# Edge-loop accumulation of the graph layer: choice of the running-sum source per item, with the related SBUF tables and layout

A Trainium2 kernel in raw Bass, reviewed for correctness before it was run.

## The reference

~~~python
import numpy as np
import jax
import jax.numpy as jnp
def _softmax(x, axis=-1):
    return jax.nn.softmax(x, axis=axis)
def _gelu(x):
    return jax.nn.gelu(x, approximate=True)
def _silu(x):
    return jax.nn.silu(x)
def _sigmoid(x):
    return jax.nn.sigmoid(x)
def _layernorm(x, axis=-1, eps=1e-05):
    m = jnp.mean(x, axis=axis, keepdims=True)
    v = jnp.var(x, axis=axis, keepdims=True)
    return (x - m) / jnp.sqrt(v + eps)
def _scatter_add(tgt, idx, src, axis=0):
    return tgt.at[idx].add(src)
def _segment_sum(src, seg, n):
    return jax.ops.segment_sum(src, seg, n)
kernel_name = 'mk_gnn_ffn_d1_gnn_r8_88466e'
def setup_inputs(seed: int=0):
    np.random.seed(seed)
    _w = jnp.asarray
    def _rec_inputs():
        import jax
        import jax.numpy as jnp
        _gk = jax.random.key(seed)
        x = -8.776e-05 + 1 * jax.random.normal(jax.random.fold_in(_gk, 1), (6250, 256), jnp.float32)
        _s = jax.random.randint(jax.random.fold_in(_gk, 2), (50000,), 0, 6250, jnp.int32)
        _d = jax.random.randint(jax.random.fold_in(_gk, 3), (50000,), 0, 6250, jnp.int32)
        _loop = jnp.arange(6250, dtype=jnp.int32)
        src = jnp.concatenate([_s, _d, _loop])
        dst = jnp.concatenate([_d, _s, _loop])
        _o = jnp.argsort(dst, stable=True)
        src = src[_o]
        dst = dst[_o]
        edge_attr_256 = 2.93046e-05 + 1.00006 * jax.random.normal(jax.random.fold_in(_gk, 11), (106250, 256), jnp.float32)
        return (x, src, dst, edge_attr_256)
    x, src, dst, edge_attr_256 = _rec_inputs()
    def _L0_gnn_setup():
        import jax, jax.numpy as jnp
        import numpy as np
        N, E, D = (2500, 40000, 256)
        H, C = (8, 32)
        key = jax.random.key(seed)
        ks = jax.random.split(key, 12)
        s = 1.0 / np.sqrt(D)
        return {'x': jax.random.normal(ks[0], (N, D), jnp.float32), 'edge_index': jax.random.randint(ks[1], (2, E), 0, N, jnp.int64), 'edge_attr': jax.random.normal(ks[2], (E, D), jnp.float32), 'Wq': jax.random.normal(ks[3], (D, H * C), jnp.float32) * s, 'bq': jnp.zeros((H * C,), jnp.float32), 'Wk': jax.random.normal(ks[4], (D, H * C), jnp.float32) * s, 'bk': jnp.zeros((H * C,), jnp.float32), 'Wv': jax.random.normal(ks[5], (D, H * C), jnp.float32) * s, 'bv': jnp.zeros((H * C,), jnp.float32), 'We': jax.random.normal(ks[6], (D, H * C), jnp.float32) * s, 'Ws': jax.random.normal(ks[7], (D, H * C), jnp.float32) * s, 'bs': jnp.zeros((H * C,), jnp.float32)}
    _L0_gnn_all = _L0_gnn_setup()
    _L0_gnn_in = {k: v for k, v in _L0_gnn_all.items() if k in ('Wq', 'bq', 'Wk', 'bk', 'Wv', 'bv', 'We', 'Ws', 'bs')}
    del _L0_gnn_all
    def _L0_ffn_setup():
        import jax, jax.numpy as jnp
        import numpy as np
        D_MODEL = 256
        EXPERT_DIM = 512
        NUM_EXPERTS = 8
        TOP_K = 2
        SEQ_LEN = 256
        BATCH = 2
        key = jax.random.key(seed)
        ks = jax.random.split(key, 8)
        s = 0.02
        x = jax.random.normal(ks[0], (SEQ_LEN, BATCH, D_MODEL), dtype=jnp.float32)
        Wg = jax.random.normal(ks[1], (D_MODEL, NUM_EXPERTS), dtype=jnp.float32) * s
        bg = jax.random.normal(ks[2], (NUM_EXPERTS,), dtype=jnp.float32) * s
        bias = jnp.zeros((NUM_EXPERTS,), dtype=jnp.float32)
        W1 = jax.random.normal(ks[3], (NUM_EXPERTS, D_MODEL, EXPERT_DIM), dtype=jnp.float32) * s
        b1 = jax.random.normal(ks[4], (NUM_EXPERTS, EXPERT_DIM), dtype=jnp.float32) * s
        W2 = jax.random.normal(ks[5], (NUM_EXPERTS, EXPERT_DIM, D_MODEL), dtype=jnp.float32) * s
        b2 = jax.random.normal(ks[6], (NUM_EXPERTS, D_MODEL), dtype=jnp.float32) * s
        return {'x': x, 'Wg': Wg, 'bg': bg, 'bias': bias, 'W1': W1, 'b1': b1, 'W2': W2, 'b2': b2}
    _L0_ffn_all = _L0_ffn_setup()
    _L0_ffn_in = {k: v for k, v in _L0_ffn_all.items() if k in ('Wg', 'bg', 'bias', 'W1', 'b1', 'W2', 'b2')}
    del _L0_ffn_all
    return {'x': x, 'src': src, 'dst': dst, 'edge_attr_256': edge_attr_256, 'L0_gnn_Wq': _L0_gnn_in['Wq'], 'L0_gnn_bq': _L0_gnn_in['bq'], 'L0_gnn_Wk': _L0_gnn_in['Wk'], 'L0_gnn_bk': _L0_gnn_in['bk'], 'L0_gnn_Wv': _L0_gnn_in['Wv'], 'L0_gnn_bv': _L0_gnn_in['bv'], 'L0_gnn_We': _L0_gnn_in['We'], 'L0_gnn_Ws': _L0_gnn_in['Ws'], 'L0_gnn_bs': _L0_gnn_in['bs'], 'L0_ffn_Wg': _L0_ffn_in['Wg'], 'L0_ffn_bg': _L0_ffn_in['bg'], 'L0_ffn_bias': _L0_ffn_in['bias'], 'L0_ffn_W1': _L0_ffn_in['W1'], 'L0_ffn_b1': _L0_ffn_in['b1'], 'L0_ffn_W2': _L0_ffn_in['W2'], 'L0_ffn_b2': _L0_ffn_in['b2']}
def reference(x, src, dst, edge_attr_256, L0_gnn_Wq, L0_gnn_bq, L0_gnn_Wk, L0_gnn_bk, L0_gnn_Wv, L0_gnn_bv, L0_gnn_We, L0_gnn_Ws, L0_gnn_bs, L0_ffn_Wg, L0_ffn_bg, L0_ffn_bias, L0_ffn_W1, L0_ffn_b1, L0_ffn_W2, L0_ffn_b2):
    import jax
    import jax.numpy as jnp
    def _L0_gnn_ref(x, edge_index, edge_attr, Wq, bq, Wk, bk, Wv, bv, We, Ws, bs):
        import jax, jax.numpy as jnp
        import numpy as np
        N, E, D = (2500, 40000, 256)
        H, C = (8, 32)
        n = x.shape[0]
        src, dst = (edge_index[0], edge_index[1])
        q = (x @ Wq + bq).reshape(n, H, C)
        k = (x @ Wk + bk).reshape(n, H, C)
        v = (x @ Wv + bv).reshape(n, H, C)
        e = (edge_attr @ We).reshape(-1, H, C)
        kj = k[src] + e
        alpha = jnp.einsum('ehc,ehc->eh', q[dst], kj) / jnp.sqrt(jnp.float32(C))
        amax = jax.ops.segment_max(alpha, dst, num_segments=n)
        ea = jnp.exp(alpha - amax[dst])
        denom = jax.ops.segment_sum(ea, dst, num_segments=n)
        alpha = ea / (denom[dst] + 1e-16)
        msg = (v[src] + e) * alpha[:, :, None]
        out = jax.ops.segment_sum(msg, dst, num_segments=n)
        out = out.reshape(n, H * C) + (x @ Ws + bs)
        return out
    def _L0_ffn_ref(x, Wg, bg, bias, W1, b1, W2, b2):
        import jax, jax.numpy as jnp
        import numpy as np
        D_MODEL = 256
        EXPERT_DIM = 512
        NUM_EXPERTS = 8
        TOP_K = 2
        SEQ_LEN = 256
        BATCH = 2
        x_flat = x.reshape(-1, D_MODEL)
        gate_logits = x_flat @ Wg + bg + bias
        topk_vals, topk_idx = jax.lax.top_k(gate_logits, TOP_K)
        topk_w = jax.nn.softmax(topk_vals, axis=-1)
        combine = (jax.nn.one_hot(topk_idx, NUM_EXPERTS, dtype=x.dtype) * topk_w[..., None]).sum(axis=1)
        h = jax.nn.relu(jnp.einsum('td,edh->teh', x_flat, W1) + b1)
        y = jnp.einsum('teh,ehd->ted', h, W2) + b2
        out = jnp.einsum('ted,te->td', y, combine)
        return out.reshape(x.shape)
    edge_index = jnp.stack([src, dst])
    x = x + _L0_gnn_ref(_layernorm(x, axis=-1), edge_index, edge_attr_256, L0_gnn_Wq, L0_gnn_bq, L0_gnn_Wk, L0_gnn_bk, L0_gnn_Wv, L0_gnn_bv, L0_gnn_We, L0_gnn_Ws, L0_gnn_bs)
    x = x + _L0_ffn_ref(_layernorm(x, axis=-1)[None], L0_ffn_Wg, L0_ffn_bg, L0_ffn_bias, L0_ffn_W1, L0_ffn_b1, L0_ffn_W2, L0_ffn_b2)[0]
    return x
_drawn_inputs = setup_inputs
def setup_inputs(seed=0):
    import zlib
    import numpy as np
    out = dict(_drawn_inputs(seed))
    spreads = {'L0_gnn_bq': (0.0, 0.1),
     'L0_gnn_bk': (0.0, 2.0),
     'L0_gnn_bv': (0.0, 0.1),
     'L0_gnn_bs': (0.0, 0.1),
     'L0_ffn_bias': (0.0, 0.27)}
    factors = {'L0_ffn_bg': 6.558, 'L0_ffn_b1': 21.366, 'L0_ffn_b2': 6.105}
    for name, (base, spread) in spreads.items():
        noise = np.random.default_rng([zlib.crc32(name.encode()), seed]).standard_normal(out[name].shape)
        drawn = base * np.exp(spread * noise) if base else spread * noise
        out[name] = jnp.asarray(drawn.astype(out[name].dtype))
    for name, factor in factors.items():
        out[name] = (out[name] * factor).astype(out[name].dtype)
    return out
~~~

## The kernel before

This version passed the check below.

Parts that the change does not touch are left out, as marked.

~~~python
import math
from contextlib import ExitStack
import concourse.bass as bass
from concourse import mybir
F32 = mybir.dt.float32
I32 = mybir.dt.int32
BF16 = mybir.dt.bfloat16
F32R = mybir.dt.float32r
ALU = mybir.AluOpType
ACT = mybir.ActivationFunctionType
AX_X = mybir.AxisListType.X
P = 128
H = 8
CH = 16
SEL = 4
BIG = 2.0 ** 100
PAD_DST = 1 << 20
LN_EPS = 1e-5
N_KV = 4
N_A = 4
N_W = 4
TOP = 2
def ceil_div(a, b):
    return -(-a // b)
def gnn_ffn(nc, x, src, dst, edge_attr, Wq, bq, Wk, bk, Wv, bv, We, Ws, bs, Wg, bg, gbias, W1, b1, W2, b2, out):
    N, D = x.shape
    E = edge_attr.shape[0]
    C = D // H
    KD = D // P
    NT = ceil_div(N, P)
    ET = ceil_div(E, P)
    NTAIL = N - (NT - 1) * P
    ETAIL = E - (ET - 1) * P
    NR = NT * P
    NCH = ceil_div(NT + ET - 1, CH)
    NCH += 1 - NCH % 2
    IT = NCH * CH
    IB = ceil_div(IT, P)
    RB = ceil_div(ET, P)
    SCALE = float(C) ** -0.5
    UW = D + H
    SLOT = UW + D
    NE, _, F = W1.shape
    KF = F // P
    NBK = (NR + NE * (P - 1)) // P
    NB = TOP * NBK
    assert D == 2 * P and H * C == D and 0 < ETAIL < P and NT < P
    with ExitStack() as ctx:
        def sb(name, shape, dt=F32, c=ctx):
            return c.enter_context(nc.sbuf_tensor(name, shape, dt))
        def sem(name, c=ctx):
            return c.enter_context(nc.semaphore(name))
        def counters(c, **credits):
            sems = {n: sem(n, c) for n in credits}
            def at(name, i):
                return i + (credits[name] + 1)
            def grant(eng, *names):
                for n in names:
                    eng.sem_inc(sems[n], credits[n])
            return sems, at, grant
        def dram(name, shape, dt=F32):
            return nc.dram_tensor(name, shape, dt, kind="Internal").ap()
        src_rows = dram("src_rows", (ET, P), I32)
        sel_rows = dram("sel_rows", (ET, P), I32)
        run_rows = dram("run_rows", (ET, P), I32)
        run_table = dram("run_table", (IT, P))
        reset_table = dram("reset_table", (IT, P))
        loc_table = dram("loc_table", (NCH * CH // SEL, SEL * P), BF16)
        tab_table = dram("tab_table", (P, NCH * 3 * CH))
        vk_table = dram("vk_table", (NR, 2 * D))
        skip_table = dram("skip_table", (NR, D))
        xn_table = dram("xn_table", (NR, D + TOP))
        ident = sb("ident", [P, P])
        ones = sb("ones", [P, P])
        iota_free = sb("iota_free", [P, P])
        iota_part = sb("iota_part", [P, 1])
        item_rows = sb("item_rows", [P, IT], I32)
        item_node_tile = item_rows[0:1, :]
        item_row = item_rows[32:33, :]
        chunk_tile = sb("chunk_tile", [P, NCH])
        take_i = sb("take_i", [P, NB], I32)
        put_i = sb("put_i", [P, NB], I32)
        block_expert_rows = sb("block_expert_rows", [1, NB], I32)
        block_expert = block_expert_rows[0:1, :]
        with ExitStack() as first_use:
            q_slots = sb("q_slots", [P, NT + 2, SLOT], F32R, first_use)
        node_slots = sb("node_slots", [P, NT + 2, SLOT])
        q_first, q_second = [q_slots[:, 1:NT + 2, k * D:(k + 1) * D] for k in range(2)]
        q_moving = [q_slots[:, :, :].rearrange("p j w -> p (j w)")[:, SLOT + k * D:] for k in range(2)]
        x_sb = node_slots[:, 1:NT + 1, D:2 * D]
        sums_flat = node_slots[:, :, :].rearrange("p j w -> p (j w)")
        values, counts = node_slots[:, 0:NT, 0:D], node_slots[:, 0:NT, D:UW]
        x1 = node_slots[:, 0:NT, UW:SLOT]
        xn2 = values
        def flat(ap):
            return ap.rearrange("p j d -> p (j d)")
        c_soft = ctx.enter_context(ExitStack())
        nident = sb("nident", [P, P], F32, c_soft)
        head_off = sb("head_off", [P, 1], F32, c_soft)
        carried = sb("carried", [P, NCH], F32, c_soft)
        same_tile = sb("same_tile", [P, IT], F32, c_soft)
        N_TAB = 4
        NLOC = CH // SEL
        we_sb = sb("we_sb", [P, KD, D], F32, c_soft)
        a_ring = sb("a_ring", [P, N_A, D], F32, c_soft)
        loc_c = [sb(f"loc_c{i}", [P, SEL * P], BF16, c_soft) for i in range(NLOC)]
        tab_c = sb("tab_c", [P, N_TAB, 3, CH], F32, c_soft)
        run_c = [sb(f"run_c{i}", [P, P], F32, c_soft) for i in range(2)]
        resets = [sb(f"resets{i}", [P, P + 1], F32, c_soft) for i in range(2)]
        we_loaded = sem("we_loaded", c_soft)
        a_loaded = [sem(f"a_loaded{i}", c_soft) for i in range(N_A)]
        run_loaded = [sem(f"run_loaded{i}", c_soft) for i in range(2)]
        reset_loaded = [sem(f"reset_loaded{i}", c_soft) for i in range(2)]
        loc_loaded = [sem(f"loc_loaded{i}", c_soft) for i in range(NLOC)]
        tab_loaded = [sem(f"tab_loaded{i}", c_soft) for i in range(N_TAB)]
        c_w4 = ctx.enter_context(ExitStack())
        w4 = sb("w4", [P, KD, 4 * D], F32, c_w4)
        b4 = sb("b4", [P, 4 * D], F32, c_w4)
        tab = sb("tab", [P, NCH, 3, CH], F32, c_w4)
        src_idx, dst_loc, mask = tab[:, :, 0, :].bitcast(I32), tab[:, :, 1, :], tab[:, :, 2, :]
        with ExitStack() as c1:
            def sb1(name, shape, dt=F32):
                return sb(name, shape, dt, c1)
            def ps1(name, shape):
                return c1.enter_context(nc.psum_tensor(name, shape, F32))
            assert IB <= RB and IT <= 1024
            dst_sb = sb1("dst_sb", [P, RB, P], I32)
            reset_f = dst_sb[:, 0:IB, :].bitcast(F32)
            lasts = sb1("lasts", [P, RB])
            thr_i = sb1("thr_i", [P, NT], I32)
            thr = sb1("thr", [P, NT])
            below = sb1("below", [P, NT, RB])
            below_n = sb1("below_n", [P, NT])
            step_at = sb1("step_at", [NT, 1])
            ii_i = sb1("ii_i", [P, IT], I32)
            ii = ii_i[:, :].bitcast(F32)
            ip_i = sb1("ip_i", [P, IB], I32)
            ip = sb1("ip", [P, IB])
            if_i = sb1("if_i", [P, P], I32)
            pp_i = sb1("pp_i", [P, 1], I32)
            head_i = sb1("head_i", [P, 1], I32)
            stepped = sb1("stepped", [NT, IT])
            node_tile_rep = sb1("node_tile_rep", [P, IT])
            t_rep = sb1("t_rep", [P, IT])
            t_item = sb1("t_item", [P, IB])
            t_idx = sb1("t_idx", [P, IB], I32)
            pad_dst = sb1("pad_dst", [1, P], I32)
            pad_src = sb1("pad_src", [1, P], I32)
            pad_run = sb1("pad_run", [1, P], I32)
            last_dst = sb1("last_dst", [1, 1], I32)
            run_g, src_g, sel_g = [sb1(f"{n}_g", [P, IB, P], I32) for n in ("run", "src", "sel")]
            run_f, src_f, loc_f = [g[:, :, :].bitcast(F32) for g in (run_g, src_g, sel_g)]
            m_lo = t_rep[:, :].rearrange("p (c i) -> p c i", i=CH)
            m_hi = ii.rearrange("p (c i) -> p c i", i=CH)
            loc_b = sb1("loc_b", [P, IB, P], BF16)
# ... lines 156 to 165 left out
            NXN = 3
# ... lines 167 to 183 left out
            BELOW, STEPPED = 1, 2
            counts_summed = sem("counts_summed", c1)
            STEP_AT, ITEMS, TILES = 1, 2, 3
# ... lines 187 to 189 left out
            RUNS, INDEX, LOCS, MASK = 1, 2, 3, 4
# ... lines 191 to 194 left out
            tail_zeroed = sem("tail_zeroed", c1)
            first_cleared = sem("first_cleared", c1)
            w_loaded = sem("w_loaded", c1)
            SG = 7
            assert NT % SG == 0
            NGR = NT // SG
# ... lines 201 to 209 left out
            IH = IT // 2
            assert IH <= 512
            nf = IT // P
            n_last = IT - nf * P
            FLOATS, LOCALS, TURNS, MASKS = 2, 4, 8, 8 + IB + 1
            RUNS_OUT, LOCS_OUT, TAB_OUT = 4, 9, MASKS + 4
            assert TAB_OUT < NT - 6
            def rows_in(b, total=IT):
                return min(P, total - b * P)
            block = c1.enter_context(nc.Block())
            @block.sync
            def _(sp):
# ... lines 222 to 246 left out
                def to_table(table, tile):
                    sp.dma_start(table[0:nf * P, :].rearrange("(b p) e -> p b e", p=P), tile[:, 0:nf, :]).then_inc(tables_written, 16)
                    if n_last:
                        sp.dma_start(table[nf * P:IT, :], tile[0:n_last, nf, :]).then_inc(tables_written, 16)
                def edge_loop_inputs():
                    sp.dma_start(we_sb[:, :, :], We.rearrange("(k p) n -> p k n", p=P)).then_inc(we_loaded, 16)
                    for i in range(N_A):
                        row = sp.value_load(item_row[0:1, i:i + 1], min_val=0, max_val=E - P)
                        sp.dma_start(a_ring[:, i, :], edge_attr[bass.ds(row, P), :]).then_inc(a_loaded[i], 16)
                    sp.wait_ge(tables_written, 16 * (1 + 3 * (2 if n_last else 1)))
                    sp.dma_start(tab_c[:, 0, :, :].rearrange("p t i -> p (t i)"), tab_table[:, 0:3 * CH]).then_inc(tab_loaded[0], 16)
                    sp.dma_start(run_c[0][:, :], run_table[0:CH, :][:, None, :].to_broadcast([CH, H, P])).then_inc(run_loaded[0], 16)
# ... lines 259 to 276 left out
                    sp.wait_ge(s["kv_out_ready"], at("kv_out_ready", j))
                    sp.dma_start(vk_table[j * P:(j + 1) * P, :], kv_out[par][:, :]).then_inc(stored[par], 16)
                    sp.wait_ge(s["skip_out_ready"], at("skip_out_ready", j))
                    sp.dma_start(skip_table[j * P:(j + 1) * P, :], skip_out[par][:, :]).then_inc(stored[par], 16)
                sp.wait_ge(stored[0], 16 + 32 * ceil_div(NT, 2))
                sp.wait_ge(stored[1], 16 + 32 * (NT // 2))
                sp.wait_ge(tables_written, 16 * (1 + 3 * (2 if n_last else 1)))
            @block.gpsimd
            def _(pool):
                g = nc.gpsimd
                grant(pool, "q_second_ready")
                g.memset(node_slots[:, 0, 0:UW], 0.0).then_inc(first_cleared, 1)
                g.memset(pad_src[:, :], 0).then_inc(pads_set, 1)
                g.memset(pad_dst[:, :], PAD_DST).then_inc(pads_set, 1)
                pool.wait_ge(last_loaded, 16)
                g.tensor_copy(pad_run[:, :], last_dst[:, :].to_broadcast([1, P])).then_inc(pads_set, 1)
                g.iota(if_i[:, :], [[1, P]], base=0, channel_multiplier=0).then_inc(iotas, 1)
                g.iota(pp_i[:, :], [[1, 1]], base=0, channel_multiplier=1).then_inc(iotas, 1)
                g.iota(thr_i[:, :], [[P, NT]], base=P, channel_multiplier=0).then_inc(iotas, 1)
                g.iota(ii_i[:, :], [[1, IT]], base=0, channel_multiplier=0).then_inc(iotas, 1)
                g.iota(ip_i[:, :], [[P, IB]], base=0, channel_multiplier=1).then_inc(iotas, 1)
                for got in (run_g, src_g, sel_g):
                    g.memset(got[:, nf:IB, :], 0).then_inc(iotas, 1)
                pool.wait_ge(iotas, 8)
                pool.wait_ge(rows_written, 16 * 9)
                pool.wait_ge(t_idx_ready, 2)
                for rows, got, got_sem in ((run_rows, run_g, gathered[0]), (src_rows, src_g, gathered[1]),
                                           (sel_rows, sel_g, gathered[2])):
                    for b in range(IB):
                        n = rows_in(b)
                        g.indirect_dma_start(
                            out=got[0:n, b, :], out_offset=None, in_=rows,
                            in_offset=bass.IndirectOffsetOnAxis(ap=t_idx[0:n, b:b + 1], axis=0)).then_inc(got_sem, 16)
                def resets():
                    pool.wait_ge(tables_ready, RUNS)
                    g.memset(reset_f[:, :, 0:1], 0.0).then_inc(resets_ready, 1)
                    g.tensor_tensor(reset_f[:, :, 1:P], run_f[:, :, 1:P], run_f[:, :, 0:P - 1], ALU.subtract).then_inc(resets_ready, 1)
                def second_part(j):
                    pool.wait_ge(s["q_first_ready"], at("q_first_ready", j))
                    pool.wait_ge(s["skip_out_ready"], at("skip_out_ready", j))
                    g.tensor_tensor(q_second[:, j, :], q_full[j % 2][:, :], q_first[:, j, :].bitcast(F32), ALU.subtract
                                    ).then_inc(s["q_second_ready"], 1)
                for j in range(NT):
                    second_part(j)
                    if j == RUNS_OUT - 1:
                        resets()
                pool.wait_ge(first_cleared, 1)
            @block.scalar
            def _(act):
                grant(act, "xnT_ready")
                def root(g):
                    act.wait_ge(s["var_ready"], at("var_ready", g))
                    nc.scalar.activation(sd[:, g * SG:(g + 1) * SG], vp[:, g * SG:(g + 1) * SG], ACT.Sqrt).then_inc(s["sd_ready"], 1)
                def tile(j):
                    act.wait_ge(s["xn_turned"], at("xn_turned", j))
                    act.wait_ge(s["projected"], at("projected", j - 2))
                    nc.scalar.copy(xnT[j % 2][:, :], ps_t[j % 2][:, 0:D]).then_inc(s["xnT_ready"], 1)
                def first_part(j):
                    act.wait_ge(s["q_out"], at("q_out", j))
# ... lines 336 to 393 left out
            def _(dve):
# ... lines 395 to 410 left out
                then(v.tensor_copy(iota_part[:, :], pp_i[:, :]))
                v.tensor_scalar(ident[:, :], iota_free[:, :], iota_part[:, 0:1], None, ALU.is_equal)
                nb = full // P
                dve.wait_ge(dst_loaded, 16 * (2 if nb else 1))
                if nb:
                    v.tensor_copy(lasts[:, 0:nb], dst_sb[:, 0:nb, P - 1])
# ... lines 417 to 420 left out
                dve.wait_ge(counts_summed, STEP_AT)
                then(v.tensor_scalar(step_at[:, :], ps_small[0:NT, 0:1], float(ET - 1), iota_part[0:NT, 0:1], ALU.min, ALU.add))
                v.tensor_scalar(stepped[:, :], ii[0:NT, :], step_at[:, 0:1], None, ALU.is_gt).then_inc(steps_ready, 1)
                v.memset(nt_back[:, :], 0.0)
                v.tensor_copy(head_off[:, :], head_i[:, :])
                dve.wait_ge(counts_summed, ITEMS)
                sizes = [(0, nf, P)] + ([(nf, IB, n_last)] if n_last else [])
                for a, b, n in sizes:
                    then(v.tensor_tensor(t_item[0:n, a:b], ip[0:n, a:b], ps_small[0:n, 8 + a:8 + b], ALU.subtract))
                for a, b, n in sizes:
                    v.tensor_scalar(t_idx[0:n, a:b], t_item[0:n, a:b], float(ET - 1), None, ALU.min).then_inc(t_idx_ready, 1)
                if not n_last:
                    dve.sem_inc(t_idx_ready, 1)
                for a, b, n in sizes:
                    then(v.tensor_scalar(nt_back[0:n, a:b], ps_small[0:n, 8 + a:8 + b], -float(P), None, ALU.mult))
                then(v.tensor_scalar(head_off[:, :], head_off[:, :], BIG / H, None, ALU.mult))
                dve.wait_ge(counts_summed, TILES)
                v.tensor_copy(node_tile_rep[:, 0:IH], ps_rep[0][:, 0:IH])
                then(v.tensor_copy(node_tile_rep[:, IH:IT], ps_rep[1][:, 0:IH]))
                v.tensor_copy(item_node_tile, node_tile_rep[0:1, :])
                v.tensor_copy(chunk_tile[:, :], node_tile_rep[:, 0:IT:CH])
                then(v.tensor_tensor(t_rep[:, :], ii, node_tile_rep[:, :], ALU.subtract))
                then(v.tensor_scalar(t_rep[:, :], t_rep[:, :], float(P), float(E - P), ALU.mult, ALU.min))
                then(v.tensor_copy(item_row, t_rep[32:33, :]))
                then(v.memset(q_slots[:, NT + 1, 0:2 * D].bitcast(F32), 0.0))
                v.memset(same_tile[:, 0:1], 0.0)
                then(v.tensor_tensor(same_tile[:, 1:IT], node_tile_rep[:, 1:IT], node_tile_rep[:, 0:IT - 1], ALU.is_equal))
                def floats(step):
                    if step == 0:
                        dve.wait_ge(gathered[0], 16 * IB)
                        v.tensor_scalar(run_f, run_g[:, :, :], BIG, None, ALU.mult).then_inc(tables_ready, 1)
                    else:
                        dve.wait_ge(gathered[1], 16 * IB)
                        v.tensor_copy(src_f, src_g[:, :, :])
                def locals_(step):
                    if step == 0:
                        dve.wait_ge(gathered[2], 16 * IB)
                        then(v.tensor_copy(loc_f, sel_g[:, :, :]))
                    elif step == 1:
# ... lines 460 to 462 left out
                    elif step == 2:
                        then(v.tensor_scalar(loc_f, loc_f, float(P), None, ALU.min))
                        dve.sem_inc(tables_ready, 1)
                    else:
                        v.tensor_copy(loc_b[:, :, :], loc_f).then_inc(tables_ready, 1)
                def columns(b):
                    n = rows_in(b)
                    m = ps_m[b % 2]
                    dve.wait_ge(turned, b + 1)
                    some = slice(b * P // CH, (b * P + n) // CH)
                    v.tensor_copy(src_idx[:, some, :], m[:, 0:n].rearrange("p (c i) -> p c i", i=CH))
                    v.tensor_copy(first_run[:, some], m[:, P:P + n:CH])
                    v.tensor_copy(last_run[:, some], m[:, 2 * P + CH - 1:2 * P + n:CH])
                    v.tensor_copy(dst_loc[:, some, :], m[:, 3 * P:3 * P + n].rearrange("p (c i) -> p c i", i=CH)).then_inc(turned_copied, 1)
                def masks(step):
                    if step == 0:
                        dve.wait_ge(turned_copied, IB)
                        v.tensor_scalar(part_big[:, :], iota_part[:, :], BIG, None, ALU.mult)
                        v.tensor_scalar(nident[:, :], ident[:, :], -1.0, None, ALU.mult)
                        v.tensor_scalar(m_lo, dst_loc, 0.0, BIG, ALU.is_lt, ALU.mult)
                    elif step == 1:
                        then(v.tensor_scalar(m_hi, dst_loc, P - 0.5, BIG, ALU.is_gt, ALU.mult))
                    elif step == 2:
                        v.tensor_tensor(mask, m_lo, m_hi, ALU.add).then_inc(tables_ready, 1)
                        v.memset(carried[:, :], 0.0)
                        v.tensor_tensor(runs_on[:, 1:NCH], first_run[:, 1:NCH], last_run[:, 0:NCH - 1], ALU.is_equal)
                        then(v.tensor_scalar(node_run[:, :], chunk_tile[:, :], float(P) * BIG, part_big[:, 0:1], ALU.mult, ALU.add))
                    else:
                        then(v.tensor_tensor(here[:, :], first_run[:, :], node_run[:, :], ALU.is_equal))
                        then(v.tensor_tensor(here[:, :], here[:, :], same_tile[:, 0:IT:CH], ALU.mult))
                        then(v.scalar_tensor_tensor(out=carried[:, 1:NCH], in0=here[:, 1:NCH], scalar=SCALE, in1=runs_on[:, 1:NCH],
                                                    op0=ALU.mult, op1=ALU.mult))
                def measure(j):
                    for i, (ga, gb) in enumerate(pieces):
                        if j == ga * SG:
                            dve.wait_ge(x_loaded[i], 16 * (2 if i == len(pieces) - 1 else 1))
                    v.bn_stats(stat[:, j, :], x_sb[:, j, :]).then_inc(s["stat_ready"], 1)
                def aggregate(j):
# ... lines 501 to 506 left out
                REFINEMENTS = 5
                def refine(g, step):
# ... lines 509 to 518 left out
                    elif step == 3:
                        dve.wait_ge(s["scaled"], at("scaled", g))
                        v.tensor_scalar(r3[:, a:b], r2[:, a:b], -0.5, 1.5, ALU.mult, ALU.add).then_inc(s["halved"], 1)
                    else:
                        dve.wait_ge(s["halved"], at("halved", g))
                        v.tensor_tensor(rstd[:, a:b], r0[:, a:b], r3[:, a:b], ALU.mult).then_inc(s["refined"], 1)
# ... lines 525 to 544 left out
                AHEAD = 2
                REFINED_IN = (SG + 1) // 2
                def statistics(j, place):
                    g, r = j // SG + 1, j % SG
                    if g >= NGR:
                        return
                    first = g * SG
                    if r < REFINED_IN:
                        tiles = [t for t in (2 * r, 2 * r + 1) if t < SG]
                        if place < 2 and place < len(tiles):
                            measure(first + tiles[place])
                        elif place == 2:
                            for t in tiles:
                                aggregate(first + t)
                        elif place == 3 and r == REFINED_IN - 1:
# ... lines 560 to 588 left out
        with ExitStack() as c3:
            def sb3(name, shape, dt=F32):
                return sb(name, shape, dt, c3)
            def ps3(name, shape):
                return c3.enter_context(nc.psum_tensor(name, shape, F32))
            KW = 2 * P + H
# ... lines 595 to 597 left out
            selT = [sb3(f"selT{i}", [P, SEL * P], F32R) for i in range(2)]
            ve_ke = sb3("ve_ke", [P, 2 * CH + 2, UW])
            sel = sb3("sel", [P, N_W, P])
            alpha = [sb3(f"alpha{i}", [P, P]) for i in range(2)]
# ... lines 602 to 615 left out
            ps_e = [ps3(f"ps_e{i}", [P, 512]) for i in range(2)]
            ps_u = [ps3(f"ps_u{i}", [P, 512]) for i in range(2)]
            ps_ak = ps3("ps_ak", [P, 512])
            ps_rx = ps3("ps_rx", [P, 512])
# ... lines 620 to 629 left out
            FIRST_WEIGH = 11
            LAG = dict(weigh=FIRST_WEIGH + N_KV,
# ... lines 632 to 658 left out
            def _(sp):
# ... lines 660 to 670 left out
                def load(c, par, steps):
                    for kind, i, back in steps:
# ... lines 673 to 688 left out
                        sp.wait_ge(s["a_turned"], at("a_turned", c * CH + (i - N_A)))
                        sp.dma_start(a_ring[:, i % N_A, :], edge_attr[bass.ds(row, P), :]).then_inc(a_loaded[i % N_A], 16)
                over_chunks(sp, load)
            @block.gpsimd
# ... lines 693 to 821 left out
            def _(pe):
# ... lines 823 to 825 left out
                def turn(c, par, i):
# ... lines 827 to 830 left out
                    last.then_inc(s["a_turned"], 1)
                def node_tile_of(c, i):
                    return pe.value_load(item_node_tile[0:1, bass.ds(c * CH + i, 1)], min_val=0, max_val=NT)
                def project(c, i, n):
# ... lines 835 to 841 left out
                    for part in range(2):
                        last = t.matmul(ps_e[i % 2][:, D:2 * D], selT[i // SEL % 2][:, i % SEL * P:(i % SEL + 1) * P],
                                        q_moving[part][:, bass.ds(n * SLOT, D)], start=(part == 0), stop=(part == 1))
                    last.then_inc(s["e_ready"], 1)
                def emit(c, par, steps):
                    n = node_tile_of(c, 0) if steps[0][0] == "score" else None
                    for kind, i, back in steps:
                        if kind == "score":
                            if isinstance(c, int) and c == 0 and i == 0:
# ... lines 851 to 856 left out
                            if i + 1 < CH:
                                n = node_tile_of(c, i + 1)
                        elif kind == "keys":
                            run = run_c[1 - par]
# ... lines 861 to 882 left out
                        elif kind == "sum":
                            m = (c - back) * CH + i
                            pe.wait_ge(s["weighted"], at("weighted", m))
                            pe.wait_ge(s["sel_ready"], at("sel_ready", m))
                            pe.wait_ge(s["acc_added"], at("acc_added", m - 2))
                            t.matmul(ps_u[i % 2][:, 0:UW], sel[:, i % N_W, :], ve_ke[:, (par + back) % 2 * CH + i, :],
                                     start=True, stop=True).then_inc(s["summed"], 1)
                over_chunks(pe, emit, what="sum", parts={0: "keys", 3: "scores", 6: "minima", 10: "turn_scores"})
            @block.vector
            def _(dve):
                v = nc.vector
                grant(dve, "ve_added", "kq_ready", "acc_added", "rescaled", "softmax_done")
                for i in range(2):
                    v.memset(resets[i][:, P:P + 1], 0.0).then_inc(s["setup"], 1)
# ... lines 897 to 904 left out
                def score(c, par, i, meanwhile):
# ... lines 906 to 909 left out
                    if c * CH + i >= 2:
                        dve.wait_ge(s["alpha_ready"], at("alpha_ready", c * CH + i - 2))
                    to, ke = par * CH + i, 2 * CH + i % 2
                    v.tensor_tensor(ve_ke[:, to:ke + 1:ke - to, 0:D], kv.rearrange("p (t d) -> p t d", t=2),
                                    e[:, None, :].to_broadcast([P, 2, D]), ALU.add).then_inc(s["ve_added"], 1)
                    meanwhile()
# ... lines 916 to 921 left out
                def softmax(c, par, part):
# ... lines 923 to 940 left out
                    elif part == "least":
# ... lines 942 to 947 left out
                        v.scalar_tensor_tensor(out=least[:, :], in0=off_last[:, :], scalar=min_l[1 - par][:, 0:1], in1=least[:, :],
                                               op0=ALU.add, op1=ALU.min).then_inc(s["least_ready"], 1)
                    else:
                        dve.wait_ge(s["least_ready"], at("least_ready", c - 1))
                        v.tensor_tensor(least[:, :], ps_a, least[:, :], ALU.subtract).then_inc(s["shifted_ready"], 1)
                        dve.wait_ge(s["key_kept"], at("key_kept", c - 1))
                        dve.sem_inc(s["softmax_done"], 1)
                def rescale(c, before):
                    a = by_head(sums_flat[:, bass.ds(before * SLOT, D)], C)
                    held = sums_flat[:, bass.ds(before * SLOT + D, H)]
                    dve.wait_ge(s["ea_ready"], at("ea_ready", c))
                    dve.sem_inc(s["softmax_pace"], 1)
                    dve.wait_ge(s["acc_added"], at("acc_added", c * CH - 1))
                    v.tensor_tensor(a, a, factor[:, :, None].to_broadcast([P, H, C]), ALU.mult).then_inc(s["values_rescaled"], 1)
                    v.tensor_tensor(held, held, factor[:, :], ALU.mult).then_inc(s["rescaled"], 1)
                    dve.wait_ge(s["values_rescaled"], at("values_rescaled", c))
                    dve.wait_ge(s["rescaled"], at("rescaled", c))
                    dve.sem_inc(s["softmax_pace"], 1)
                last_tile = []
                def node_tile_of(c, i):
                    return dve.value_load(item_node_tile[0:1, bass.ds(c * CH + i, 1)], min_val=0, max_val=NT)
                def add(c, i, n, before):
                    m = c * CH + i
                    to, sofar = [sums_flat[:, bass.ds(k * SLOT, UW)] for k in (n, before)]
                    dve.wait_ge(s["summed"], at("summed", m))
                    dve.wait_ge(s["acc_added"], at("acc_added", m - 1))
                    v.scalar_tensor_tensor(out=to, in0=sofar, scalar=same_tile[:, m:m + 1], in1=ps_u[i % 2][:, 0:UW], op0=ALU.mult, op1=ALU.add
                                           ).then_inc(s["acc_added"], 1)
                def emit(c, par, steps):
                    adds = [(b, k) for kind, k, b in steps if kind == "add"]
                    places = max(1, len([1 for kind, k, b in steps if kind == "score"]))
                    tiles = []
                    def load_next(place):
                        if len(adds) > 0 and place + len(adds) >= places:
                            b, k = adds.pop(0)
                            tiles.append(node_tile_of(c - b, k))
                    for kind, i, back in steps:
                        if kind == "score":
                            score(c, par, i, lambda: load_next(i))
                        elif kind != "add":
                            softmax(c, par, kind)
                        else:
                            if not tiles:
                                load_next(CH)
                            n = tiles.pop(0)
                            before = last_tile[0] if last_tile else n
                            if i == 0:
                                rescale(c - back, before)
                            add(c - back, i, n, before)
                            last_tile[:] = [n]
                over_chunks(dve, emit, what="add", parts={3: "scan", 4: "scan_back", 6: "own", 7: "least", 8: "shift"})
        c_soft.close()
        gate_w = sb("gate_w", [P, TOP, NT])
        logits = sb("logits", [P, NT, NE])
        gates = sb("gates", [P, NT, TOP])
        w1_sb = sb("w1_sb", [P, KD, NE * F])
        w2_sb = sb("w2_sb", [P, KF, NE * D])
        experts_loaded = sem("experts_loaded")
        x1_stored = sem("x1_stored")
        xn_stored = sem("xn_stored")
        with ExitStack() as c4:
            def sb4(name, shape, dt=F32):
                return sb(name, shape, dt, c4)
            wg_sb = sb4("wg_sb", [P, KD, NE])
            bg_sb = sb4("bg_sb", [P, NE])
            gb_sb = sb4("gb_sb", [P, NE])
            bias_sb = sb4("bias_sb", [P, NE])
            SG = 7
            groups = [(j, min(SG, NT - j)) for j in range(0, NT, SG)]
            NGR = len(groups)
# ... lines 1018 to 1030 left out
            ps_t = [c4.enter_context(nc.psum_tensor(f"ps_t4{i}", [P, 512], F32)) for i in range(2)]
            ps_g = c4.enter_context(nc.psum_tensor("ps_g4", [P, 512], F32))
# ... lines 1033 to 1047 left out
            def by_heads(ap):
                return ap.rearrange("p j (h c) -> p j h c", c=C)
            block = c4.enter_context(nc.Block())
            @block.sync
# ... lines 1052 to 1167 left out
        with ExitStack() as c5:
            def sb5(name, shape, dt=F32):
                return sb(name, shape, dt, c5)
            NQ = 7
# ... lines 1172 to 1207 left out
            ps_held = c5.enter_context(nc.psum_tensor("ps_held", [P, 512], F32))
            be = sb5("be", [1, NB])
            ps_pre = [c5.enter_context(nc.psum_tensor(f"ps_pre{k}", [P, 512], F32)) for k in range(TOP)]
            ps_tot = [c5.enter_context(nc.psum_tensor(f"ps_tot{k}", [P, 512], F32)) for k in range(TOP)]
# ... lines 1212 to 1228 left out
            NQS = TOP * NT // NQ
# ... lines 1230 to 1266 left out
            def _(dve):
# ... lines 1268 to 1330 left out
                for q in range(NQS):
# ... lines 1332 to 1335 left out
                    v.tensor_tensor(in_hi[:, q % 2, :, :], nb[:, None, :].to_broadcast([P, NQ, NBK]),
                                    hi[:, c][:, :, None].to_broadcast([P, NQ, NBK]), ALU.is_equal).then_inc(hi_spread, 1)
                    v.tensor_tensor(in_lo[q * NQ // NT][:, j, :], iota_free[:, None, :].to_broadcast([P, NQ, P]),
                                    lo[:, c][:, :, None].to_broadcast([P, NQ, P]), ALU.is_equal).then_inc(lo_spread, 1)
                    dve.wait_ge(hi_spread, q + 1)
                    v.tensor_tensor(by_part[:, q % 2, :, 1, :], in_hi[:, q % 2, :, :],
# ... lines 1342 to 1362 left out
        with ExitStack() as c7:
# ... lines 1364 to 1374 left out
            ps_t = [c7.enter_context(nc.psum_tensor(f"ps_t7{i}", [P, 512], F32)) for i in range(2)]
            ps_h = [c7.enter_context(nc.psum_tensor(f"ps_h7{i}", [P, 512], F32)) for i in range(2)]
            ps_y = [c7.enter_context(nc.psum_tensor(f"ps_y7{i}", [P, 512], F32)) for i in range(2)]
# ... lines 1378 to 1402 left out
            def _(pool):
                def take(b):
                    pool.wait_ge(s["x_turned"], at("x_turned", b - 2))
                    pool.wait_ge(s["gate_read"], at("gate_read", b - 2))
                    nc.gpsimd.indirect_dma_start(
                        out=t_in[b % 2][:, :], out_offset=None, in_=xn_table,
                        in_offset=bass.IndirectOffsetOnAxis(ap=take_i[:, b:b + 1], axis=0)).then_inc(x_loaded[b % 2], 16)
                def put(b):
                    pool.wait_ge(s["y_ready"], at("y_ready", b))
# ... lines 1412 to 1420 left out
                BEHIND = 5
# ... lines 1422 to 1426 left out
                for i in range(4):
                    pool.wait_ge(y_stored[i], 16 * (NB // 4))
            @block.scalar
            def _(act):
# ... lines 1431 to 1437 left out
                def take_weights(b, par):
                    ex = expert_of(act, b)
                    act.wait_ge(s["h_summed"], at("h_summed", b - 2))
                    act.sem_inc(s["act_pace"], 1)
                    nc.scalar.copy(w1_now[par][:, :, :], w1_sb[:, :, bass.ds(ex * F, F)]).then_inc(s["w1_ready"], 1)
                    return ex
                def activate(b, par):
# ... lines 1445 to 1525 left out
_INS = ["x", "src", "dst", "edge_attr_256", "L0_gnn_Wq", "L0_gnn_bq", "L0_gnn_Wk", "L0_gnn_bk", "L0_gnn_Wv", "L0_gnn_bv",
        "L0_gnn_We", "L0_gnn_Ws", "L0_gnn_bs", "L0_ffn_Wg", "L0_ffn_bg", "L0_ffn_bias", "L0_ffn_W1", "L0_ffn_b1",
        "L0_ffn_W2", "L0_ffn_b2"]
def kernel(**inputs):
# ... lines 1530 to 1535 left out
    for name in _INS:
        a = _np.ascontiguousarray(inputs[name])
        arrays[f"in_{name}"] = a
        args.append(nc.dram_tensor(f"in_{name}", a.shape, _mybir.dt.from_np(a.dtype), kind="ExternalInput").ap())
    n, d = inputs["x"].shape
    args.append(nc.dram_tensor("out_0", (n, d), F32, kind="ExternalOutput").ap())
# ... lines 1542 to 1545 left out
~~~

## The change

The vector engine's per-item add should become a plain `tensor_tensor` of the running sum and the PSUM result, in place of a `scalar_tensor_tensor` that multiplies the previous sum by a same-tile flag. A zero slot is appended to the node buffer, and a table `item_sums_from` says for each item whether to continue from its own tile's slot or start from zeros. The flag table is then needed only in the first phase and moves there. The expert-per-block row moves into a spare partition of `item_rows` to recover space.

~~~diff
--- before.py
+++ after.py
@@ -76,20 +76,21 @@
         iota_part = sb("iota_part", [P, 1])
         item_rows = sb("item_rows", [P, IT], I32)
         item_node_tile = item_rows[0:1, :]
         item_row = item_rows[32:33, :]
+        item_sums_from = item_rows[64:65, :]
         chunk_tile = sb("chunk_tile", [P, NCH])
         take_i = sb("take_i", [P, NB], I32)
         put_i = sb("put_i", [P, NB], I32)
-        block_expert_rows = sb("block_expert_rows", [1, NB], I32)
-        block_expert = block_expert_rows[0:1, :]
+        block_expert = item_rows[96:97, 0:NB]
         with ExitStack() as first_use:
-            q_slots = sb("q_slots", [P, NT + 2, SLOT], F32R, first_use)
-        node_slots = sb("node_slots", [P, NT + 2, SLOT])
+            q_words = sb("q_words", [P, (NT + 2) * SLOT + UW], F32R, first_use)
+        sums_flat = sb("node_words", [P, (NT + 2) * SLOT + UW])
+        ZEROS = NT + 2
+        q_slots, node_slots = [w[:, 0:(NT + 2) * SLOT].rearrange("p (j w) -> p j w", w=SLOT) for w in (q_words, sums_flat)]
         q_first, q_second = [q_slots[:, 1:NT + 2, k * D:(k + 1) * D] for k in range(2)]
-        q_moving = [q_slots[:, :, :].rearrange("p j w -> p (j w)")[:, SLOT + k * D:] for k in range(2)]
+        q_moving = [q_words[:, SLOT + k * D:(NT + 2) * SLOT] for k in range(2)]
         x_sb = node_slots[:, 1:NT + 1, D:2 * D]
-        sums_flat = node_slots[:, :, :].rearrange("p j w -> p (j w)")
         values, counts = node_slots[:, 0:NT, 0:D], node_slots[:, 0:NT, D:UW]
         x1 = node_slots[:, 0:NT, UW:SLOT]
         xn2 = values
         def flat(ap):
@@ -97,9 +98,8 @@
         c_soft = ctx.enter_context(ExitStack())
         nident = sb("nident", [P, P], F32, c_soft)
         head_off = sb("head_off", [P, 1], F32, c_soft)
         carried = sb("carried", [P, NCH], F32, c_soft)
-        same_tile = sb("same_tile", [P, IT], F32, c_soft)
         N_TAB = 4
         NLOC = CH // SEL
         we_sb = sb("we_sb", [P, KD, D], F32, c_soft)
         a_ring = sb("a_ring", [P, N_A, D], F32, c_soft)
@@ -139,8 +139,9 @@
             if_i = sb1("if_i", [P, P], I32)
             pp_i = sb1("pp_i", [P, 1], I32)
             head_i = sb1("head_i", [P, 1], I32)
             stepped = sb1("stepped", [NT, IT])
+            same_tile = sb1("same_tile", [P, IT])
             node_tile_rep = sb1("node_tile_rep", [P, IT])
             t_rep = sb1("t_rep", [P, IT])
             t_item = sb1("t_item", [P, IB])
             t_idx = sb1("t_idx", [P, IB], I32)
@@ -285,8 +286,9 @@
             def _(pool):
                 g = nc.gpsimd
                 grant(pool, "q_second_ready")
                 g.memset(node_slots[:, 0, 0:UW], 0.0).then_inc(first_cleared, 1)
+                g.memset(sums_flat[:, ZEROS * SLOT:], 0.0).then_inc(first_cleared, 1)
                 g.memset(pad_src[:, :], 0).then_inc(pads_set, 1)
                 g.memset(pad_dst[:, :], PAD_DST).then_inc(pads_set, 1)
                 pool.wait_ge(last_loaded, 16)
                 g.tensor_copy(pad_run[:, :], last_dst[:, :].to_broadcast([1, P])).then_inc(pads_set, 1)
@@ -319,9 +321,9 @@
                 for j in range(NT):
                     second_part(j)
                     if j == RUNS_OUT - 1:
                         resets()
-                pool.wait_ge(first_cleared, 1)
+                pool.wait_ge(first_cleared, 2)
             @block.scalar
             def _(act):
                 grant(act, "xnT_ready")
                 def root(g):
@@ -442,10 +444,8 @@
                 then(v.tensor_tensor(t_rep[:, :], ii, node_tile_rep[:, :], ALU.subtract))
                 then(v.tensor_scalar(t_rep[:, :], t_rep[:, :], float(P), float(E - P), ALU.mult, ALU.min))
                 then(v.tensor_copy(item_row, t_rep[32:33, :]))
                 then(v.memset(q_slots[:, NT + 1, 0:2 * D].bitcast(F32), 0.0))
-                v.memset(same_tile[:, 0:1], 0.0)
-                then(v.tensor_tensor(same_tile[:, 1:IT], node_tile_rep[:, 1:IT], node_tile_rep[:, 0:IT - 1], ALU.is_equal))
                 def floats(step):
                     if step == 0:
                         dve.wait_ge(gathered[0], 16 * IB)
                         v.tensor_scalar(run_f, run_g[:, :, :], BIG, None, ALU.mult).then_inc(tables_ready, 1)
@@ -476,15 +476,20 @@
                     v.tensor_copy(dst_loc[:, some, :], m[:, 3 * P:3 * P + n].rearrange("p (c i) -> p c i", i=CH)).then_inc(turned_copied, 1)
                 def masks(step):
                     if step == 0:
                         dve.wait_ge(turned_copied, IB)
+                        v.memset(same_tile[:, 0:1], 0.0)
+                        v.tensor_tensor(same_tile[:, 1:IT], node_tile_rep[:, 1:IT], node_tile_rep[:, 0:IT - 1], ALU.is_equal)
                         v.tensor_scalar(part_big[:, :], iota_part[:, :], BIG, None, ALU.mult)
                         v.tensor_scalar(nident[:, :], ident[:, :], -1.0, None, ALU.mult)
                         v.tensor_scalar(m_lo, dst_loc, 0.0, BIG, ALU.is_lt, ALU.mult)
                     elif step == 1:
                         then(v.tensor_scalar(m_hi, dst_loc, P - 0.5, BIG, ALU.is_gt, ALU.mult))
                     elif step == 2:
                         v.tensor_tensor(mask, m_lo, m_hi, ALU.add).then_inc(tables_ready, 1)
+                        then(v.scalar_tensor_tensor(out=t_rep[:, :], in0=node_tile_rep[:, :], scalar=-float(ZEROS), in1=same_tile[:, :],
+                                                    op0=ALU.add, op1=ALU.mult))
+                        v.tensor_scalar(item_sums_from, t_rep[64:65, :], float(ZEROS), None, ALU.add)
                         v.memset(carried[:, :], 0.0)
                         v.tensor_tensor(runs_on[:, 1:NCH], first_run[:, 1:NCH], last_run[:, 0:NCH - 1], ALU.is_equal)
                         then(v.tensor_scalar(node_run[:, :], chunk_tile[:, :], float(P) * BIG, part_big[:, 0:1], ALU.mult, ALU.add))
                     else:
@@ -965,23 +970,24 @@
                     dve.sem_inc(s["softmax_pace"], 1)
                 last_tile = []
                 def node_tile_of(c, i):
                     return dve.value_load(item_node_tile[0:1, bass.ds(c * CH + i, 1)], min_val=0, max_val=NT)
-                def add(c, i, n, before):
+                def sums_from(c, i):
+                    return dve.value_load(item_sums_from[0:1, bass.ds(c * CH + i, 1)], min_val=0, max_val=ZEROS)
+                def add(c, i, n):
                     m = c * CH + i
-                    to, sofar = [sums_flat[:, bass.ds(k * SLOT, UW)] for k in (n, before)]
+                    to, sofar = [sums_flat[:, bass.ds(k * SLOT, UW)] for k in n]
                     dve.wait_ge(s["summed"], at("summed", m))
                     dve.wait_ge(s["acc_added"], at("acc_added", m - 1))
-                    v.scalar_tensor_tensor(out=to, in0=sofar, scalar=same_tile[:, m:m + 1], in1=ps_u[i % 2][:, 0:UW], op0=ALU.mult, op1=ALU.add
-                                           ).then_inc(s["acc_added"], 1)
+                    v.tensor_tensor(to, sofar, ps_u[i % 2][:, 0:UW], ALU.add).then_inc(s["acc_added"], 1)
                 def emit(c, par, steps):
                     adds = [(b, k) for kind, k, b in steps if kind == "add"]
                     places = max(1, len([1 for kind, k, b in steps if kind == "score"]))
                     tiles = []
                     def load_next(place):
                         if len(adds) > 0 and place + len(adds) >= places:
                             b, k = adds.pop(0)
-                            tiles.append(node_tile_of(c - b, k))
+                            tiles.append((node_tile_of(c - b, k), sums_from(c - b, k)))
                     for kind, i, back in steps:
                         if kind == "score":
                             score(c, par, i, lambda: load_next(i))
                         elif kind != "add":
@@ -989,13 +995,13 @@
                         else:
                             if not tiles:
                                 load_next(CH)
                             n = tiles.pop(0)
-                            before = last_tile[0] if last_tile else n
+                            before = last_tile[0] if last_tile else n[0]
                             if i == 0:
                                 rescale(c - back, before)
-                            add(c - back, i, n, before)
-                            last_tile[:] = [n]
+                            add(c - back, i, n)
+                            last_tile[:] = [n[0]]
                 over_chunks(dve, emit, what="add", parts={3: "scan", 4: "scan_back", 6: "own", 7: "least", 8: "shift"})
         c_soft.close()
         gate_w = sb("gate_w", [P, TOP, NT])
         logits = sb("logits", [P, NT, NE])
~~~

## The check

The check is the build for the chip, then a run in the instruction-level simulator with its race detector on. The run must end, and the outputs must be finite and agree with the reference within bounds. The ways it can end:

A. it passes
B. a data race: two accesses to the same memory (SBUF, PSUM or DRAM) that nothing orders, a PSUM bank conflict among them
C. a semaphore race: a wait that different increments can meet, or an increment or clear that is not ordered with a wait and can change what the wait sees
D. deadlock or hang: instructions wait on each other for ever, whether the build finds the cycle, the simulator stops, or the run times out
E. NaN or inf turns up in an output or on the way
F. wrong values: finite, but they differ from the reference by more than the check allows
G. a read of memory that was never written or still holds another tile's data, or an access out of bounds
H. the build refuses the kernel: no space, an operand or instruction that the hardware rules do not allow, or a check of the builder such as low-precision accumulation
I. the chip stops the program with an error

## The review, before the run

Sizes: N=6250 and E=106250 give NT=49, ET=831, NCH=55, IT=880, IB=7. UW=264, SLOT=520, ZEROS=51, NB=112.

**1. Reuse of `t_rep` in `masks` (least trusted).** `m_lo` is a view of `t_rep`. In step 2, `v.tensor_tensor(mask, m_lo, m_hi, ALU.add)` reads it. The next DVE instruction, `then(v.scalar_tensor_tensor(out=t_rep[:, :], ...` overwrites it with no wait between. This is a write after a read on one in-order engine: the earlier instruction consumes its input before the later one can write. The documented same-engine hazard is read-after-write. A detector that also demands a semaphore here would report it.

The read-after-write edges are covered:
- `same_tile` and `m_lo` (step 0) precede `then(... m_hi ...)` in step 1.
- `t_rep` is closed by `then` before `item_sums_from` reads it.
- `item_sums_from` precedes the `then` on `node_run`, which closes step 2. The reader is in the next Block.
- The step 3 read of `same_tile[:, 0:IT:CH]` comes later still.

**2. Table values.** `(node_tile - 51) * same + 51` gives the node tile when the flag is 1 and 51 when it is 0. These are exact small integers, written to I32. `same_tile[:, 0:1]` is zeroed, so item 0 starts from the zero slot. The one pad item 879 has tile 49, differs from its predecessor, and also starts from zeros. `t_rep[64:65, :]` and `item_rows[64:65, :]` share a start partition, and all 880 columns are written.

**3. Zero slot.** `sums_flat[:, ZEROS * SLOT:]` is columns 26520..26783, exactly UW wide. The highest read is 51·520+264 = 26784, the tensor's end. No visible write reaches it: `q_slots` and `node_slots` stop at 26520, and adds and rescales use tiles ≤ 49. `q_moving` reads end at 26512. Two Pool memsets each add 1 to `first_cleared` and the final wait is 2, so both finish inside the first Block. Slot 0 is still cleared, which the chunk 0 `rescale` needs.

**4. Aliasing.** `q_words` and `sums_flat` have the same size, and the first is released before the second is allocated, so they still overlay. The 3-D views have the same strides as before.

**5. The add.** `to, sofar` unpack `(node tile, source)` in that order. In place, the output equals in0 exactly; otherwise the source is the disjoint zero slot. Only one operand is in PSUM. The wait on `acc_added` m−1 still orders the running sum, and there is still one increment per add. PE's wait on m−2 before refilling `ps_u` is unchanged. `rescale` still gets the previous tile through `last_tile`, as before. The extra `value_load` adds one register per queued item, consumed soon after.

**6. `block_expert`.** Row 96 is a legal quadrant start, disjoint from rows 0, 32 and 64. It is used only after the edge loop. Its source row is probably `be` on partition 0; one input with an output in another quadrant is acceptable. An unseen op taking both `be` and `block_expert` as inputs would be refused.

**7. Space.** The permanent allocation grows by 1056−448 = 608 bytes per partition. The edge loop loses 3520 for `same_tile`, while the first phase holds it either way. The later phases hold about 113 KB plus 68 KB of experts and tables before their own buffers. The Trainium skill's SBUF page gives about 208 KiB usable, so they may be tight. Moving the 448-byte row suggests the space was budgeted.

**8. Semaphores and numerics.** One `then` is removed and one added on the same engine, so the total is unchanged; no visible wait depends on its position. No cross-engine cycle is introduced. `sofar*1 + u` and `sofar*0 + u` become the same sums, so the values are unchanged.

Chances: A 71%, B 12%, C 1%, D 1%, E 1%, F 3%, G 3%, H 7%, I 1%.

Forecast: A.

## The result

The version failed with a data race.

~~~text
RaceCondition: Single-core race (core 0)
WRITE(t_rep) without proper synchronization with prior op READ(t_rep) which is DVE instruction #258, but this WRITE is only synchronized with DVE instructions through #256.
Prior Instruction I-1951 : DVE TensorTensor out=[dt.float32@tab_set+32:[[2640, 128], [48, 55], [1, 16]]] in=[dt.float32@t_rep_set:[[880, 128], [1, 880]], dt.float32@ii_i_set:[[880, 128], [1, 880]]] op=AluOpType.add  update:S[tables_ready]++1
Current Instruction I-1952 : DVE TensorScalarPtr out=[dt.float32@t_rep_set:[[880, 128], [1, 880]]] in=[dt.float32@node_tile_rep_set:[[880, 128], [1, 880]], -51, dt.float32@same_tile_set:[[880, 128], [1, 880]]] op0=AluOpType.add reverse0=False op1=AluOpType.mult reverse1=False apply_transpose=False is_tensor_scalar_addr=False is_scalar_tensor_tensor=True is_tensor_tensor_scan=False negate_second_output=False  update:S[dve_step]++1
~~~

## The repair

A later version passed the same check. Against the failing version:

~~~diff
--- before.py
+++ after.py
@@ -480,18 +480,19 @@
                         v.memset(same_tile[:, 0:1], 0.0)
                         v.tensor_tensor(same_tile[:, 1:IT], node_tile_rep[:, 1:IT], node_tile_rep[:, 0:IT - 1], ALU.is_equal)
                         v.tensor_scalar(part_big[:, :], iota_part[:, :], BIG, None, ALU.mult)
                         v.tensor_scalar(nident[:, :], ident[:, :], -1.0, None, ALU.mult)
                         v.tensor_scalar(m_lo, dst_loc, 0.0, BIG, ALU.is_lt, ALU.mult)
                     elif step == 1:
                         then(v.tensor_scalar(m_hi, dst_loc, P - 0.5, BIG, ALU.is_gt, ALU.mult))
                     elif step == 2:
                         v.tensor_tensor(mask, m_lo, m_hi, ALU.add).then_inc(tables_ready, 1)
+                        dve.wait_ge(tables_ready, MASK)
                         then(v.scalar_tensor_tensor(out=t_rep[:, :], in0=node_tile_rep[:, :], scalar=-float(ZEROS), in1=same_tile[:, :],
                                                     op0=ALU.add, op1=ALU.mult))
                         v.tensor_scalar(item_sums_from, t_rep[64:65, :], float(ZEROS), None, ALU.add)
                         v.memset(carried[:, :], 0.0)
                         v.tensor_tensor(runs_on[:, 1:NCH], first_run[:, 1:NCH], last_run[:, 0:NCH - 1], ALU.is_equal)
                         then(v.tensor_scalar(node_run[:, :], chunk_tile[:, :], float(P) * BIG, part_big[:, 0:1], ALU.mult, ALU.add))
                     else:
                         then(v.tensor_tensor(here[:, :], first_run[:, :], node_run[:, :], ALU.is_equal))
                         then(v.tensor_tensor(here[:, :], here[:, :], same_tile[:, 0:IT:CH], ALU.mult))
~~~

## Why

**The fault.** The first phase declares `m_lo = t_rep[:, :].rearrange("p (c i) -> p c i", i=CH)`, so `m_lo` and `t_rep` are the same bytes. In `masks`, step 2 begins with `v.tensor_tensor(mask, m_lo, m_hi, ALU.add).then_inc(tables_ready, 1)`, which reads them. The change places directly after it a `then(v.scalar_tensor_tensor(out=t_rep[:, :], ...` that overwrites all 880 columns on all partitions. Nothing between the two makes the vector engine wait for the add. This is a write after a read on one engine.

The version before had no such pair. After the mask add it never wrote `t_rep` again in the lines shown; the next instruction was `v.memset(carried[:, :], 0.0)`.

**How the message comes about.** Each operand identifies its line.
- The prior instruction, I-1951, writes `tab_set+32`. That is plane 2 of `tab`, since 2 · CH = 32, so it is `mask`.
- It reads `t_rep_set` (`m_lo`) and `ii_i_set` (`m_hi`), and its update is `S[tables_ready]++1`.
- The current instruction, I-1952, has the constant -51, which is `-float(ZEROS)` with ZEROS = 49 + 2, and it writes `t_rep_set`.

The read is DVE instruction #258. The last DVE instruction whose completion had been waited for is #256, so the read is not covered. The listing does not show which lines #256 and #257 are.

Two things in the code look like protection and are not. The add does have an increment, on `tables_ready`, but at this point the vector engine does not wait on it. The writer is wrapped in `then`, but the tool prints its update as `S[dve_step]++1`. That signals the write's own completion, so it can order only what follows.

**The repair.** The one added line is `dve.wait_ge(tables_ready, MASK)`, placed between the add and the write. `MASK` is 4. The increments shown are one in `floats`, one `sem_inc` in step 2 of `locals_`, one on `loc_b`, and the add's own. If the lines left out add none, the count reaches 4 only when the add has completed. With the wait, the read has finished before the write is allowed to start. This is a true ordering edge, not a rename that hides the pair from the checker. It cannot block for ever: the instruction that supplies the fourth increment stands earlier in the same engine's order, and the repaired version passed.

**What has nothing to do with it.** The repair is that single line. The zero slot, the `q_words` and `sums_flat` layout, `item_sums_from`, the plain `tensor_tensor` in `add`, the second `first_cleared` increment and the move of `block_expert` are all unchanged in the version that passed.

**What is not settled.** The definition of `then` is among the lines left out; its meaning here is read from the printed update and from its use. Computing the product into a tile that the add does not read should also remove the conflict; that is not run. Whether the unordered pair would ever have produced a wrong mask is not shown, since the run stopped at the race.

## On a chip

Nothing shown settles this. Between consecutive vector instructions, the Trainium skill's VectorE page reports stale results for reads after writes and no measurement for a write after a read. Other pages of the skill call the vector queue in-order, but the VectorE page says that an instruction which is not held starts before the previous pipe has emptied. If the write did overtake the read, entries of `mask` could be wrong; no run shows that happening.

## The review in hindsight

The review found the exact pair, put it first as the least trusted place, and wrote that a detector which also demands a semaphore here would report it. It then forecast A and gave B 12%.

The step that went wrong is "the earlier instruction consumes its input before the later one can write. The documented same-engine hazard is read-after-write." Its second sentence agrees with the pages; its first is stated by none of them. In-order issue was taken as enough for a write after a read, though the VectorE page lets an instruction that is not held start early. Both sentences were then weighed against a report, as if the race detector followed the list of hazards measured on silicon. The check was stated to run with the detector on, so the question was whether any wait orders the pair, not whether the hardware would misbehave.

The code answered that question before any run. The add's only increment goes to `tables_ready`, no `dve.wait_ge` stands between it and the next line, and that line writes the aliased tile. The kernel places its semaphores by hand, so nothing else would supply the wait. The review itself wrote "with no wait between" and still let the engine's order outweigh it.

The rest held: the table values, the zero slot's bounds, the aliasing, the space and the add itself are unchanged in the version that passed.

## What to carry to other kernels

When a change reuses a scratch tile, list every view of its bytes under other names and find each reader and writer before the new write that has not been waited for, on the same engine as well as on others. In a hand-synchronised kernel under this race detector, program order on the vector engine did not excuse a write after a read: a wait that covers the reader's completion, or an explicit drain, must stand between them. An increment attached to the reader does not hold the writer back until the writer's engine waits for it, directly or through a chain of waits, and an increment on the writer cannot order the writer itself after the reader.
